# A change to a kernel

A Trainium2 kernel in raw Bass. Each change is traced through the code before it is run; then its result is given, and at the end why.

## The inputs

From the reference program:

~~~python
kernel_name = 'mk_conv_attn_hybrid_d2_conv_nhwc256_r4_418cd7'
~~~

The reference program's inputs, by name, type and shape:

~~~text
x: float32 [32, 56, 56, 64]
L0_conv_kernel: float32 [3, 3, 64, 64]
L1_attn_Wk: float32 [64, 64]
L1_attn_bk: float32 [64]
L1_attn_Wq: float32 [64, 64]
L1_attn_bq: float32 [64]
L1_attn_Wv: float32 [64, 64]
L1_attn_bv: float32 [64]
L1_attn_Wr: float32 [64, 64]
L1_attn_br: float32 [64]
L1_ffn_Wg: float32 [64, 8]
L1_ffn_bg: float32 [8]
L1_ffn_W1: float32 [8, 64, 256]
L1_ffn_b1: float32 [8, 256]
L1_ffn_W2: float32 [8, 256, 64]
L1_ffn_b2: float32 [8, 64]
~~~

## The kernel

This version passes the check below. Parts that the changes do not touch are left out, as marked.

~~~python
from contextlib import ExitStack
import concourse.bass as bass
from concourse import mybir
F32 = mybir.dt.float32
I32 = mybir.dt.int32
U32 = mybir.dt.uint32
ALU = mybir.AluOpType
ACT = mybir.ActivationFunctionType
AX = mybir.AxisListType
IMAGES, HW, C = 32, 56, 64
PAIRS = IMAGES // 2
TOKENS = HW * HW
ALL = IMAGES * TOKENS
J = TOKENS // 64
NB = 7
JB = J // NB
BL = JB * 64
ROWS = HW // NB
TQ, TR = 112, 28
LC = 112
CH = BL // LC
NCH = NB * CH
PADW, PADH = HW + 2, HW + 1
E, HID = 8, 256
EPS = 1e-5
CONV_EPS = 0.001
GROUPS = 64 // 8
NEG = -3.0e38
CLASSES = E * (E - 1) // 2
BLK = 512
BT = BLK // 128
RW = 132
COL_X, COL_W, COL_ID = C, 2 * C, 2 * C + 2
NOWHERE = 0xFFFFFF
OPENED = -(-2 * TOKENS // BLK)
NO_BLOCK = CLASSES + OPENED * PAIRS
FIRST_TURN = 5
PER_TURN = 12
BLOCKS = ALL // BLK + CLASSES
TURNS = PAIRS + 2
TAIL0 = PER_TURN * (TURNS - FIRST_TURN)
TAIL = BLOCKS - TAIL0
RING = 4
SLOTS = 256
assert SLOTS >= BLOCKS + 2
assert PER_TURN % RING == 0 and TAIL % RING == 0
EARLY, QUEUED = 7, 2
def guaranteed(pairs):
    return -((CLASSES * (BLK - 1) - pairs * 2 * TOKENS) // BLK)
for turn_ in range(FIRST_TURN, TURNS):
    taken = PER_TURN * (turn_ - FIRST_TURN)
    assert guaranteed(turn_ - 2) >= taken + EARLY + 2
    assert guaranteed(turn_ - 1) >= taken + PER_TURN + 2
SPAN = 170
GUESS = float(0x5f3759df - 0x400000 + 0x40000000)
def plan():
    steps = []
    def at(slot, name, *args, behind=0):
        behind += int(slot // SPAN)
        steps.append((round(slot % SPAN, 3), len(steps), name, args, behind))
    w = SPAN / PER_TURN
    for i in range(PER_TURN):
        for dt, part in BLOCK_STEPS:
            at(i * w + dt * w, part, i)
    at(0, "clear")
    for k in range(14):
        at(4 + 1.3 * (k % 7) + 32 * (k // 7), "tx", k // 7, k % 7)
        if k % 7 in (3, 6):
            at(4 + 1.3 * (k % 7) + 32 * (k // 7) + 0.5, "raw_free", k // 7, k % 7 // 6)
    for k in range(8):
        at(15 + 32 * (k // 4) + 1.5 * (k % 4), "stats", k // 4, k % 4)
    at(54, "gs")
    at(55, "gs_end")
    for r in range(4):
        at(59 + 2 * r, "norm", r)
    for b in range(NB):
        at(76 + 12 * b, "cv", b)
    at(120, "tok")
    at(125, "ids", behind=1)
    for b in range(NB):
        at(1 + 2.6 * b, "yt", b, behind=1)
        at(3 + 2.6 * b, "ln_m", 0, b, behind=1)
        s = 36 + 1.3 * b
        at(s, "ln_x", 0, b, behind=1)
        at(s + 0.4, "ln_sq", 0, b, behind=1)
        at(s + 2.0, "ln_v", 0, b, behind=1)
    at(47.5, "ln_r", 0, behind=1)
    for b in range(NB):
        s = 51.5 + 3.3 * b
        at(s, "ln_c", 0, b, behind=1)
        at(s + 1, "k", b, behind=1)
        at(s + 1.4, "qv", b, 0, behind=1)
        at(s + 1.9, "qv", b, 1, behind=1)
        at(s + 3.5, "qs", b, behind=1)
    at(76.1, "kmax", behind=1)
    at(76.2, "exp", behind=1)
    for b in range(NB):
        at(80 + 1.2 * b, "kt", b, behind=1)
        at(83 + 1.6 * b, "qn", b, behind=1)
        if b < NB - 1:
            at(82.5 + 1.2 * (b if b < NB - 2 else NB - 1), "cx", b, behind=1)
    at(81, "ksum", behind=1)
    at(91, "m", behind=1)
    for b in range(NB):
        s = 92 + 2.3 * b
        at(s, "qb", b, behind=1)
        at(s + 2, "out", b, behind=1)
        at(s + 3, "ln_m", 1, b, behind=1)
        at(s + 3.5, "ln_x", 1, b, behind=1)
        at(s + 3.9, "ln_sq", 1, b, behind=1)
        at(s + 6, "ln_v", 1, b, behind=1)
    at(114, "ln_r", 1, behind=1)
    for b in range(NB):
        s = 118 + 2 * b
        at(s, "ln_c", 1, b, behind=1)
        at(s + 1.5, "xg", b, behind=1)
        at(s + 4, "lg", b, behind=1)
    s = 170
    at(s, "gate_a", behind=1)
    at(s + 5, "gate_e", behind=1)
    at(s + 6, "route_a", behind=1)
    at(s + 15, "rt", behind=1)
    at(s + 15.5, "gate_b", behind=1)
    at(s + 17, "route_b", behind=1)
    at(s + 31, "queue_a", behind=1)
    at(s + 34, "qt", behind=1)
    at(s + 36, "queue_b", behind=1)
    at(s + 30, "sorted", behind=1)
    for j in range(J):
        at(s + 30.5 + 1.25 * j, "sc", j, behind=1)
    steps.sort(key=lambda x: (x[0], x[1]))
    return [(name, args, behind) for _, _, name, args, behind in steps]
BLOCK_STEPS = ((0.0, "b_h0"), (0.08, "b_ev"), (0.16, "b_h1"), (0.32, "b_xt"), (0.48, "b_y0"), (0.64, "b_yt"),
               (0.66, "b_ld"), (0.8, "b_y1"), (0.95, "b_sc"))
BLOCK_KINDS = tuple(name for _, name in BLOCK_STEPS)
SCHEDULE = plan()
PRE_KINDS = ("tx", "gs", "cv", "yt", "k", "qv", "qb", "kt", "cx", "m", "out", "xg", "lg", "rt", "qt")
FILLS = [(s[0],) + s[1] for s in SCHEDULE if s[0] in PRE_KINDS]
BEHIND = {(s[0],) + s[1]: s[2] for s in SCHEDULE if s[0] in PRE_KINDS}
LAST_FILL = ("qt", "end")
FULL = max(BEHIND.values())
TURN_FILLS = [[f for f in FILLS if 0 <= t - BEHIND[f] < PAIRS] for t in range(TURNS)]
TURN_FILLS[-1].append(LAST_FILL)
BEHIND[LAST_FILL] = TURNS - PAIRS
FILLS_BEFORE = [sum(len(f) for f in TURN_FILLS[:t]) for t in range(TURNS)]
assert FULL < FIRST_TURN and len(FILLS) % 2 == 0 and FILLS_BEFORE[FULL] % 2 == 0, (len(FILLS), FILLS_BEFORE)
GATE_A, ROUTE_A, GATE_B, ROUTE_B = 12, 8, 8, 20
QUEUE_A, QUEUE_B, LAST_A = 11, 1, 3
NG = GATE_A + ROUTE_A + GATE_B + ROUTE_B + QUEUE_A + QUEUE_B
GATE_AT = {"gate_a": 0, "route_a": GATE_A, "gate_b": GATE_A + ROUTE_A, "route_b": GATE_A + ROUTE_A + GATE_B,
           "queue_a": NG - QUEUE_A - QUEUE_B, "queue_b": NG - QUEUE_B, "last_a": NG, "last_q": NG + LAST_A,
           "last_b": NG + LAST_A + QUEUE_A}
GATE_LEN = {"gate_a": GATE_A, "route_a": ROUTE_A, "gate_b": GATE_B, "route_b": ROUTE_B, "queue_a": QUEUE_A,
            "queue_b": QUEUE_B, "last_a": LAST_A, "last_q": QUEUE_A, "last_b": QUEUE_B}
def build_program(nc, x, conv, Wk, bk, Wq, bq, Wv, bv, Wr, br, Wg, bg, W1, b1, W2, b2, out):
    ctx = ExitStack()
    with ctx:
        def sb(name, shape, dt=F32):
            return ctx.enter_context(nc.sbuf_tensor(name, shape, dt))
        def sem(name):
            return ctx.enter_context(nc.semaphore(name))
        rows = nc.dram_tensor("rows", ((NO_BLOCK + 1) * BLK, RW), F32)
        w1x = nc.dram_tensor("w1x", (E * C, HID + 1), F32)
        w2x = nc.dram_tensor("w2x", (E * 128, 2 * C + 2), F32)
        x_tok = sb("x_tok", [128, J, C])
        raw = sb("raw", [128, TR, 128])
        xpad = sb("xpad", [128, 2, PADH, PADW])
        QT = sb("QT", [128, NCH, 128])
        VT = sb("VT", [128, NCH, 128])
        KT = sb("KT", [128, 2, CH, 128])
        conv_y = sb("conv_y", [128, TOKENS])
        xc = conv_y[:, :].rearrange("p (j c) -> p j c", c=C)
        spare = QT[:, :, :].rearrange("p h k -> p (h k)")
        one_hot = spare[:, 0:CLASSES * J].rearrange("p (c j) -> p c j", j=J)
        rank = spare[:, CLASSES * J:2 * CLASSES * J + 1]
        q_m = spare[:, 0:8 * CLASSES].rearrange("p (k h c) -> p k h c", k=4, h=2)
        tri = spare[:, 0:CLASSES].unsqueeze(1)
        lg_t, lg_rest, lg = (spare[:, o:o + J * E].rearrange("p (j e) -> p j e", e=E)
                         for o in (0, J * E, 2 * CLASSES * J + 1))
        keys = sb("keys", [128, TOKENS])
        R = sb("R", [128, J, RW])
        ln_x = sb("ln_x", [128, 2, JB, C])
        ln_sq = sb("ln_sq", [128, JB, C])
        lnv = sb("lnv", [128, 4, J])
        Q = sb("Q", [128, 2, BL])
        q_max = sb("q_max", [LC, CH * 16])
        q_sum = sb("q_sum", [LC, 2, CH * 16])
        xgT = sb("xgT", [128, 2, BT * 128])
        g = sb("g", [128, 10, J])
        cnt = sb("cnt", [128, CLASSES])
        place_at = sb("place_at", [128, J], U32)
        cls = sb("cls", [128, 7, CLASSES])
        cls_i = sb("cls_i", [128, 3, CLASSES], I32)
        opened = sb("opened", [128, 1])
        q_col = sb("q_col", [128, 2, 4])
        queue = sb("queue", [33, SLOTS], I32)
        q_pair, q_base = queue[0:2, :], queue[32:33, :]
        xb = sb("xb", [128, RING, BT, RW])
        w1b = sb("w1b", [128, RING, HID + 1])
        w2b = sb("w2b", [128, RING, 2, 2 * C + 2])
        xts = sb("xts", [128, 2, BLK])
        h_sb = sb("h_sb", [128, 2, 2, 2, BLK])
        y_sb = sb("y_sb", [128, 2, BLK])
        y_w = sb("y_w", [128, BT, 2, C])
        o_sb = sb("o_sb", [128, 2, BT, C])
        filler = sb("filler", [128, RW])
        conv_w = sb("conv_w", [128, 6, C])
        WT4 = sb("WT4", [128, 4, 128])
        Wg2 = sb("Wg2", [128, 2, E])
        ident = sb("ident", [128, 128])
        before = sb("before", [128, 128])
        ones = sb("ones", [128, 128])
        head_mask = sb("head_mask", [128, 128])
        pair_mean = sb("pair_mean", [128, 128])
        pair_diff = sb("pair_diff", [128, 128])
        ctx_m = sb("ctx_m", [128, 128])
        mix = ctx_m
        bq_sb = sb("bq_sb", [LC, 128])
        mix_bv = sb("mix_bv", [128, 128])
        bkr = sb("bkr", [128, 3])
        bg_sb = sb("bg_sb", [128, E])
        rev = sb("rev", [128, E])
        class_row = sb("class_row", [128, CLASSES])
        pair_row = sb("pair_row", [128, 2, CLASSES])
        slot_row = sb("slot_row", [128, 2, CLASSES])
        slot_col = sb("slot_col", [128, 2])
        step_id = sb("step_id", [128, 1], I32)
        bns = sb("bns", [128, 2, NB, 6])
        gn = sb("gn", [128, 20])
        kst = sb("kst", [128, NB])
        kred = sb("kred", [128, 3])
        w1_raw = keys[:, 0:E * (HID + 1)].rearrange("p (e m) -> p e m", e=E)
        w2_raw = keys[:, 2056:2056 + E * (2 * C + 2)].rearrange("p (e m) -> p e m", e=E)
        w_raw = conv_y[:, 0:512].rearrange("p (w m) -> p w m", w=4)
        conv_raw = conv_y[:, 512:512 + 384].rearrange("p (w m) -> p w m", w=6)
        conv_abs = conv_y[:, 896:896 + 384].rearrange("p (w m) -> p w m", w=6)
        bv_mask = conv_y[:, 1280:1408]
        psum = ctx.enter_context(nc.psum_tensor("psum", [128, 8, 512], F32))
        HB0, PRE0, YB, TB = 0, 4, 6, 7
        def sems(names):
            return {name: sem(name) for name in names.split()}
        S = sems("weights_loaded consts_pool consts_dve weights_t tables_stored "
                 "x_loaded raw_loaded00 raw_loaded01 raw_loaded10 raw_loaded11 "
                 "pre_full0 pre_full1 pre_free0 pre_free1 "
                 "gn_dve norm_act mean_dve centred_dve var_dve rsqrt_dve normed_dve ln_act v_act qs_dve kmax_dve exp_act "
                 "qmul_pool ctx_dve "
                 "xn_act loading gate_dve ids_pool gate_act sorting scattered cleared queue_end "
                 "rows_in0 rows_in1 rows_in2 rows_in3 w_in0 w_in1 w_in2 w_in3 "
                 "xt_full xt_free h_full h_ready y_full y_free yt_full yt_free o_ready o_step "
                 "o_begun o_stored0 o_stored1")
        PER = dict(x_loaded=16, raw_loaded00=32, raw_loaded01=32, raw_loaded10=32, raw_loaded11=32,
                   gn_dve=19, norm_act=4, mean_dve=2 * NB, centred_dve=2 * NB, var_dve=2 * NB, rsqrt_dve=24,
                   normed_dve=2 * NB, ln_act=2 * NB, v_act=2 * NB,
                   qs_dve=4 * NB, kmax_dve=2, exp_act=2, qmul_pool=NB, ctx_dve=1,
                   gate_dve=NG, cleared=16, xn_act=NB, ids_pool=1, gate_act=1, scattered=16 * J)
        def at(name, n, c):
            value = n * PER[name] + max(c, 0)
            return S[name], max(value, 0) if isinstance(value, int) else value
        def place(n, fill):
            turn = n + BEHIND[fill]
            if isinstance(turn, int):
                k = FILLS_BEFORE[turn] + TURN_FILLS[turn].index(fill)
                return k % 2, k // 2
            k = FILLS.index(fill)
            return k % 2, turn * (len(FILLS) // 2) + (FILLS_BEFORE[FULL] - FULL * len(FILLS)) // 2 + k // 2
        def bank_of(n, *fill):
            return psum[:, PRE0 + place(n, fill)[0], :]
        def filled(n, *fill):
            if isinstance(n, int) and n < 0:
                return S["pre_full0"], 0
            bank, before_ = place(n, fill)
            return S[f"pre_full{bank}"], before_ + 1
        def empty(n, *fill):
            bank, before_ = place(n, fill)
            return S[f"pre_free{bank}"], before_
        def emptied(n, *fill):
            if isinstance(n, int) and n < 0:
                return S["pre_free0"], 0
            bank, before_ = place(n, fill)
            return S[f"pre_free{bank}"], before_ + 1
        def drained(n, *fills, by=None):
            last = {}
            for fill in sorted(fills, key=lambda f: (BEHIND[f], FILLS.index(f))):
                bank, before_ = place(n, fill)
                last[bank] = before_ + 1
            return [(S[f"pre_free{bank}"], value) for bank, value in last.items()
                    if by is None or place(n, by)[0] != bank]
        def latest(kind, n, steps):
            last = {}
            for offset, fill in sorted(steps, key=lambda s: (s[0] + BEHIND[s[1]], FILLS.index(s[1]))):
                if not (isinstance(n, int) and n + offset < 0):
                    bank, before_ = place(n + offset, fill)
                    last[bank] = before_ + 1
            return [(S[f"{kind}{bank}"], value) for bank, value in last.items()]
        def all_filled(n, *steps):
            return latest("pre_full", n, steps)
        def all_drained(n, *steps):
            return latest("pre_free", n, steps)
        def pre_free(n, fill):
            return S[f"pre_free{place(n, fill)[0]}"]
        def block_at(q4, i):
            return q4 + i // RING, i % RING
        def blocks_done(name, block, per=1, more=0):
            q4, i = block
            value = q4 * (RING * per) + (i * per + more)
            return S[name], max(value, 0) if isinstance(value, int) else value
        def ring_done(name, block, ring, per):
            q4, i = block
            value = q4 * (RING // ring * per) + (i // ring + 1) * per
            return S[f"{name}{i % ring}"], max(value, 0) if isinstance(value, int) else value
# ... lines 311 to 313 left out
            def turn(n, blocks):
                for name, args, behind in SCHEDULE:
                    if name in BLOCK_KINDS:
                        if blocks and blk is not None:
                            blk(name, *block_at(turn_block(n), args[0]), n, args[0])
                    elif not isinstance(n, int) or 0 <= n - behind < PAIRS:
                        pre(n - behind, name, *args)
# ... lines 321 to 338 left out
        LAST = block_at(BLOCKS // RING, -1)
        def turn_block(n):
            return (n - FIRST_TURN) * (PER_TURN // RING)
        block = ctx.enter_context(nc.Block())
        @block.sync
        def _(sp):
            def row(n):
                return n if isinstance(n, int) else bass.ds(n, 1)
            def pre(n, name, *a):
# ... lines 348 to 362 left out
                if name == "raw_free":
                    i, part = a
                    if i == 0 or not isinstance(n, int) or n + 1 < PAIRS:
                        sp.wait_ge(*filled(n, "tx", i, 3 if part == 0 else 6))
                        sp.sem_inc(S["loading"], 1)
                        load_raw(n + i, 1 - i, part)
            def clear(first, blocks):
                if isinstance(first, int):
                    dst = rows[first * BLK:(first + blocks) * BLK, :]
                else:
                    dst = rows[bass.ds(first * BLK, blocks * BLK), :]
                sp.dma_start(dst.rearrange("(k p) w -> p k w", p=128),
                             filler[:, :].unsqueeze(1).to_broadcast([128, blocks * BT, RW])).then_inc(S["cleared"], 16)
            def load_raw(n, i, part):
                src = xp[row(n), i]
                if not isinstance(n, int):
                    src = src.rearrange("o m -> (o m)")
                r = slice(16 * part, min(16 * part + 16, TR))
                body = src.rearrange("(q r c) -> q r c", q=TQ, r=TR)
                loaded = S[f"raw_loaded{i}{part}"]
                sp.dma_start(raw[0:TQ, r, 64:128], body[:, r]).then_inc(loaded, 16)
                sp.dma_start(raw[2:TQ, r, 0:64], body[0:TQ - 2, r]).then_inc(loaded, 16)
            def load_tok(n):
                src = xp[row(n)]
                if not isinstance(n, int):
                    src = src.rearrange("o i m -> (o i) m")
                src = src.rearrange("i (p j c) -> (i p) j c", p=64, c=C)
                sp.dma_start(x_tok[:, :, :], src).then_inc(S["x_loaded"], 16)
            def load_block(q4, i):
                r = i
                k = q4 * RING + i
                one = slice(k, k + 1) if isinstance(k, int) else bass.ds(k, 1)
                first = sp.value_load(q_base[0:1, one], min_val=0, max_val=NO_BLOCK * BLK)
                src = rows[bass.ds(first, BLK), :].rearrange("(p t) w -> p t w", t=BT)
                sp.dma_start(xb[:, r, :, :], src).then_inc(S[f"rows_in{r}"], 16)
                for half in range(2):
                    e = sp.value_load(q_pair[half:half + 1, one], min_val=0, max_val=E - 1)
                    sp.dma_start(w1b[64 * half:64 * half + 64, r, :], w1x[bass.ds(e * C, C), :]) \
                        .then_inc(S[f"w_in{r}"], 16)
                    sp.dma_start(w2b[:, r, half, :], w2x[bass.ds(e * 128, 128), :]).then_inc(S[f"w_in{r}"], 16)
            def begin():
                sp.wait_ge(S["tables_stored"], 32)
                sp.wait_ge(*emptied(FIRST_TURN - 3, "qt"))
                sp.wait_ge(*at("scattered", FIRST_TURN - 2, 0))
                load_block(0, 0)
                load_block(0, 1)
            def blk(name, q4, i, n, slot):
                if name != "b_ld":
                    return
                if n is not None and slot in (0, EARLY):
                    sp.wait_ge(*at("scattered", n - 2 if slot == 0 else n - 1, 0))
                    sp.sem_inc(S["loading"], 1)
                if n is not None and slot == QUEUED:
                    sp.wait_ge(*emptied(n - 2, "qt"))
                    sp.sem_inc(S["loading"], 1)
                if isinstance(n, int) and n == TURNS - 1 and slot == PER_TURN - 1:
                    sp.wait_ge(S["queue_end"], 1)
                if not (isinstance(q4, int) and q4 == 0 and i < 2):
# ... lines 421 to 423 left out
            def end():
                sp.wait_ge(*ring_done("o_stored", block_at(*LAST), 2, 16 * BT))
                sp.wait_ge(*ring_done("o_stored", block_at(LAST[0], LAST[1] - 1), 2, 16 * BT))
                for r in (0, 1):
                    sp.wait_ge(S[f"rows_in{r}"], 16 * (BLOCKS // RING + 1))
                    sp.wait_ge(S[f"w_in{r}"], 64 * (BLOCKS // RING + 1))
# ... lines 430 to 433 left out
            def const(ins):
                nonlocal count
                count += 1
                ins.then_inc(S["consts_pool"], 1)
                pool.wait_ge(S["consts_pool"], count)
# ... lines 439 to 493 left out
            def scatter_out(q4, i):
                pool.wait_ge(*blocks_done("o_ready", (q4, i), 1, 1))
                pool.sem_inc(S["o_begun"], 1)
                for t in range(BT):
                    pool.indirect_dma_start(
                        out_rows, bass.IndirectOffsetOnAxis(ap=xb[:, i, t, COL_ID:COL_ID + 1].bitcast(U32), axis=0),
                        o_sb[:, i % 2, t, :], None, bounds_check=ALL - 1, oob_is_err=False) \
                        .then_inc(S[f"o_stored{i % 2}"], 16)
            def blk(name, q4, i, n, slot):
                if name == "b_sc" and not (isinstance(q4, int) and q4 == 0 and i == 0):
                    scatter_out(*block_at(q4, i - 1))
            turns(pool, pre, blk, None, None, lambda: scatter_out(*LAST))
        @block.scalar
        def _(act):
            loads = 0
            def load(dst, src):
                nonlocal loads
                act.dma_start(dst, src, allow_slow_non_contiguous=True).then_inc(S["weights_loaded"], 16)
                loads += 1
# ... lines 513 to 532 left out
            def pre(n, name, *a):
# ... lines 534 to 548 left out
                elif name == "norm":
                    act.wait_ge(*at("gn_dve", n, 19))
                    r = a[0]
                    for i in range(2):
                        scale, shift = gn[:, 14 + i:15 + i], gn[:, 16 + i:17 + i]
                        for h in ((slice(0, 128),) if r > 0 else (slice(64, 128), slice(0, 64))):
                            part = xpad[h, i, 14 * r + int(r == 0 and h.start == 0):14 * r + 14, 1:1 + HW]
                            ins = act.activation(part, part, ACT.Identity, bias=shift[h, :], scale=scale[h, :])
                    ins.then_inc(S["norm_act"], 1)
                elif name == "qv":
                    b, half = a
                    act.wait_ge(*filled(n, name, b, half))
                    part = bank_of(n, name, b, half)[0:LC, :].rearrange("p (c w m) -> p c w m", c=2, w=2)
                    c0 = CH * b + 2 * half
                    act.copy(VT[0:LC, c0:c0 + 2, :], part[:, :, 1, :]).then_inc(S["v_act"], 1)
                elif name == "kt":
                    b = a[0]
# ... lines 566 to 615 left out
            def gelu(q4, i, q):
                for e in range(2):
                    if e == 0:
                        act.wait_ge(*blocks_done("h_full", (q4, i), 2, q + 1))
                        act.wait_ge(*blocks_done("y_full", block_at(q4, i - 2), 1, 1))
                        act.wait_ge(*ring_done("w_in", (q4, i), RING, 64))
                    act.activation(h_sb[:, i % 2, e, q, :], psum[:, HB0 + 2 * q + e, :], ACT.Gelu,
                                   bias=w2b[:, i, e, 2 * C + q:2 * C + q + 1]).then_inc(S["h_ready"], 1)
            def evacuate(q4, i):
                act.wait_ge(*blocks_done("y_full", (q4, i), 1, 1))
                act.wait_ge(*blocks_done("yt_full", block_at(q4, i - 2), 1, 1))
                act.activation(y_sb[:, i % 2, :], psum[:, YB, :], ACT.Identity,
                               bias=w1b[:, i, HID:HID + 1]).then_inc(S["y_free"], 1)
            def turned(q4, i):
                act.wait_ge(*blocks_done("xt_full", (q4, i), 1, 1))
                act.wait_ge(*blocks_done("h_full", block_at(q4, i - 2), 2, 2))
                act.copy(xts[0:C, i % 2, :], psum[COL_X:COL_W, TB, :])
                act.copy(xts[C:128, i % 2, :], psum[COL_X:COL_W, TB, :]).then_inc(S["xt_free"], 1)
            def blk(name, q4, i, n, slot):
                if name in ("b_h0", "b_h1"):
                    gelu(q4, i, int(name[-1]))
                elif name == "b_ev" and not (isinstance(q4, int) and q4 == 0 and i == 0):
                    evacuate(*block_at(q4, i - 1))
                elif name == "b_xt":
                    turned(*block_at(q4, i + 1))
# ... lines 641 to 644 left out
            def prepare_weights():
                pe.wait_ge(S["weights_loaded"], 16 * WEIGHT_LOADS)
                for w in range(4):
                    ins = pe.transpose(psum[:, 0, 128 * w:128 * w + 128], w_raw[:, w, :], ident[:, :])
                ins.then_inc(S["weights_t"], 1)
                pe.wait_ge(S["consts_dve"], DVE_CONSTS - 1)
                pe.matmul(psum[:, 0, 0:128], bv_mask, WT4[:, 3, :], start=True, stop=True).then_inc(S["weights_t"], 1)
                pe.wait_ge(S["consts_dve"], DVE_CONSTS)
# ... lines 653 to 758 left out
            def hidden(q4, i, q):
                if q == 0:
                    pe.wait_ge(*ring_done("w_in", (q4, i), RING, 64))
                    pe.wait_ge(*blocks_done("xt_free", (q4, i), 1, 1))
                pe.wait_ge(*blocks_done("h_ready", block_at(q4, i - 1), 4, 2 * q + 2))
                for e in range(2):
                    h = slice(64 * e, 64 * e + 64)
                    ins = pe.matmul(psum[:, HB0 + 2 * q + e, :], w1b[h, i, 128 * q:128 * q + 128], xts[h, i % 2, :],
                                    start=True, stop=True)
                ins.then_inc(S["h_full"], 1)
            def outputs(q4, i, q):
                pe.wait_ge(*blocks_done("h_ready", (q4, i), 4, 2 * q + 2))
                if q == 0:
                    pe.wait_ge(*blocks_done("y_free", block_at(q4, i - 1), 1, 1))
                for e in range(2):
                    ins = pe.matmul(psum[64 * e:64 * e + 64, YB, :], w2b[:, i, e, C * q:C * q + C],
                                    h_sb[:, i % 2, e, q, :], start=(q == 0), stop=(q == 1))
                if q == 1:
                    ins.then_inc(S["y_full"], 1)
            def turn_in(q4, i):
                pe.wait_ge(*ring_done("rows_in", (q4, i), RING, 16))
                pe.wait_ge(*blocks_done("yt_free", block_at(q4, i - 3), 1, 1))
                for t in range(BT):
                    ins = pe.transpose(psum[:, TB, 128 * t:128 * t + 128], xb[:, i, t, 0:COL_W], ident[:, :])
                ins.then_inc(S["xt_full"], 1)
            def turn_out(q4, i, last=False):
                pe.wait_ge(*blocks_done("y_free", (q4, i), 1, 1))
                pe.wait_ge(*blocks_done("xt_free", (q4, i), 1, 3))
                for t in range(BT):
                    ins = pe.transpose(psum[:, TB, 128 * t:128 * t + 128], y_sb[:, i % 2, 128 * t:128 * t + 128],
                                       ident[:, :])
                ins.then_inc(S["yt_full"], 1)
            def blk(name, q4, i, n, slot):
                if name in ("b_h0", "b_h1"):
                    hidden(q4, i, int(name[-1]))
                elif name in ("b_y0", "b_y1"):
                    outputs(q4, i, int(name[-1]))
                elif name == "b_xt":
                    turn_in(*block_at(q4, i + 1))
                elif name == "b_yt" and not (isinstance(q4, int) and q4 == 0 and i == 0):
                    turn_out(*block_at(q4, i - 1))
            def end():
                q4, i = LAST
                pe.wait_ge(*blocks_done("y_free", LAST, 1, 1))
                pe.wait_ge(*blocks_done("yt_free", block_at(q4, i - 1), 1, 1))
                pe.wait_ge(*blocks_done("xt_free", LAST, 1, 2))
                for t in range(BT):
                    ins = pe.transpose(psum[:, TB, 128 * t:128 * t + 128], y_sb[:, i % 2, 128 * t:128 * t + 128],
                                       ident[:, :])
                ins.then_inc(S["yt_full"], 1)
            def finish_queue():
                pre(PAIRS - 1, "qt", "end")
            turns(pe, pre, blk, lambda: turn_in(0, 0), finish_queue, end)
        @block.vector
        def _(dve):
            count = 0
            def const(ins, hold=True):
                nonlocal count
                count += 1
                ins.then_inc(S["consts_dve"], 1)
                if hold:
                    dve.wait_ge(S["consts_dve"], count)
# ... lines 821 to 854 left out
            def rsqrt(done, v, y, t):
                done(dve.tensor_scalar(y.bitcast(I32), v.bitcast(I32), 1, None, ALU.logical_shift_right))
                done(dve.tensor_scalar(y.bitcast(I32), y.bitcast(I32), -1.0, GUESS, ALU.mult, ALU.add))
                for _ in range(3):
                    done(dve.tensor_tensor(t, y, y, ALU.mult))
                    done(dve.tensor_tensor(t, t, v, ALU.mult))
                    done(dve.scalar_tensor_tensor(y, t, 1.5, y, ALU.add, ALU.mult))
# ... lines 862 to 880 left out
                    def done(ins):
                        nonlocal steps
                        steps += 1
                        ins.then_inc(S["rsqrt_dve"], 1)
                        dve.wait_ge(*at("rsqrt_dve", n, steps))
# ... lines 886 to 901 left out
            def gate(n, name):
                steps = GATE_AT[name]
                last = name.startswith("last")
                def done(ins):
                    nonlocal steps
                    steps += 1
                    ins.then_inc(S["gate_dve"], 1)
                    dve.wait_ge(*at("gate_dve", n, steps))
                def each(k):
                    return g[:, k, :].unsqueeze(2).to_broadcast([128, J, E])
# ... lines 912 to 917 left out
                def per_token(v):
                    return v.unsqueeze(2).to_broadcast([128, CLASSES, J])
                def per_slot(v):
                    return v.unsqueeze(1).to_broadcast([128, 2, CLASSES])
# ... lines 922 to 1004 left out
                elif name in ("queue_b", "last_b"):
# ... lines 1006 to 1008 left out
                    if last:
                        dve.wait_ge(*ring_done("w_in", block_at(turn_block(TURNS - 1), PER_TURN), RING, 64))
                    elif not isinstance(n, int) or n + 2 >= FIRST_TURN:
                        dve.wait_ge(*ring_done("w_in", block_at(turn_block(n + 2), QUEUED + 1), RING, 64))
                    done(dve.tensor_tensor(q_pair[:, :], q_pair[:, :], src[0:2, 256:256 + SLOTS], ALU.add))
                    ins = dve.scalar_tensor_tensor(q_base[:, :], src[0:1, 0:SLOTS], float(BLK), q_base[:, :],
# ... lines 1015 to 1020 left out
            def pre(n, name, *a):
# ... lines 1022 to 1056 left out
                    def done(ins):
                        nonlocal steps
                        steps += 1
                        ins.then_inc(S["gn_dve"], 1)
                        dve.wait_ge(*at("gn_dve", n, steps))
# ... lines 1062 to 1082 left out
                elif name == "qv":
                    b, half = a
                    dve.wait_ge(*filled(n, name, b, half))
                    src = bank_of(n, name, b, half)
                    part = src[0:LC, :].rearrange("p (c w m) -> p c w m", c=2, w=2)
                    c0 = CH * b + 2 * half
                    dve.wait_ge(*at("v_act", n, 2 * b + half + 1))
                    dve.tensor_tensor(QT[0:LC, c0:c0 + 2, :], part[:, :, 0, :],
                                      bq_sb[:, :].unsqueeze(1).to_broadcast([LC, 2, 128]), ALU.add) \
                        .then_inc(pre_free(n, fill), 1)
# ... lines 1093 to 1165 left out
            def blk(name, q4, i, n, slot):
                if name == "b_yt" and not (isinstance(q4, int) and q4 == 0 and i == 0):
                    combine(*block_at(q4, i - 1))
            def finish_queue():
                for name in ("last_a", "last_q", "last_b"):
                    gate(PAIRS - 1, name)
            turns(dve, pre, blk, None, finish_queue, lambda: combine(*LAST))
WEIGHT_LOADS = 2 * 10 + 2 + 2 + 4
POOL_CONSTS = 2 + 3 + 10 + 2 + 4 + 2 + 2
DVE_CONSTS = 3 + E + 6 + 3 * (E - 1) + 3 + 6 + 3
_INS = ['x', 'L0_conv_kernel', 'L1_attn_Wk', 'L1_attn_bk', 'L1_attn_Wq', 'L1_attn_bq', 'L1_attn_Wv', 'L1_attn_bv',
        'L1_attn_Wr', 'L1_attn_br', 'L1_ffn_Wg', 'L1_ffn_bg', 'L1_ffn_W1', 'L1_ffn_b1', 'L1_ffn_W2', 'L1_ffn_b2']
def kernel(**inputs):
# ... lines 1179 to 1184 left out
    for name in _INS:
        a = np.ascontiguousarray(inputs[name])
        arrays[f"in_{name}"] = a
        args.append(nc.dram_tensor(f"in_{name}", a.shape, mb.dt.from_np(a.dtype), kind="ExternalInput").ap())
    args.append(nc.dram_tensor("out_0", (IMAGES, HW, HW, C), mb.dt.float32, kind="ExternalOutput").ap())
# ... lines 1190 to 1193 left out
~~~

## The check

Each version is built for the chip and then run in the instruction-level simulator with its race detector on. The run must end, and the outputs must be finite and agree with the reference within bounds. A version can fail by a data race, a semaphore race, a deadlock, NaN or inf, wrong values, a read of memory that it has not written, or a refusal by the build. The simulator fills memory that was never written with NaN and refuses most reads of bytes that still belong to an earlier tile.

## Change 1, to the kernel above

~~~diff
--- before.py
+++ after.py
@@ -58,10 +58,10 @@
     def at(slot, name, *args, behind=0):
         behind += int(slot // SPAN)
         steps.append((round(slot % SPAN, 3), len(steps), name, args, behind))
-    w = SPAN / PER_TURN
+    starts = [8.5 * i for i in range(7)] + [59.5 + 22.1 * i for i in range(6)]
     for i in range(PER_TURN):
         for dt, part in BLOCK_STEPS:
-            at(i * w + dt * w, part, i)
+            at(starts[i] + dt * (starts[i + 1] - starts[i]), part, i)
     at(0, "clear")
     for k in range(14):
         at(4 + 1.3 * (k % 7) + 32 * (k // 7), "tx", k // 7, k % 7)
~~~

### Trace

1. The diff has one hunk, in `plan()`. It removes `w = SPAN / PER_TURN` and adds `starts`. Block i's nine steps (`b_h0` to `b_sc`) move from `i*w + dt*w` to `starts[i] + dt*(starts[i+1]-starts[i])`. No buffer, shape, bank or semaphore name changes. What changes is where block steps stand among pre steps in `SCHEDULE`, which every engine walks through `turn`.

2. Is the list long enough? It has 7 + 6 = 13 entries: 0, 8.5, ..., 51, then 59.5, 81.6, 103.7, 125.8, 147.9, 170. `starts[12]` exists. The last block's `b_sc` lands at 147.9 + 0.95*22.1 = 168.9, below 170, so no block step gains a `behind`. `w` is not used again in the printed part of `plan()`. The pre fills keep their times, so the `FILLS` order and the assert on its parity stand. The build gets past this.

3. New times of `b_ld` (dt 0.66): slot 0 at 5.61, slot 1 at 14.11, slot 2 at 22.61, slot 3 at 31.11, slot 7 at 74.09. The old ones were 9.35, 23.5, 37.7, 51.9 and 108.5.

4. The slot 7 wait: `EARLY` makes SP wait for `at("scattered", n - 1, 0)`, that is images up to n-2. Those `sc` steps stand at 200.5 + 1.25j, so behind 2, slots 30.5 to 90.5 of turn n. SP now reaches the wait at 74.09, before Pool's last scatter. PE first needs block 9 at `b_xt` of slot 8, 81.6 + 0.32*22.1 = 88.67. Pool's `b_sc` of slot 7 (80.5) needs block 6 only, combined at DVE's `b_yt` of slot 7 (73.6). No printed line makes Pool need PE past 88.67 before 90.5. The bodies of Pool's `sc` and `qn` are left out, so this place stays open but shows no cycle.

5. The slot 2 wait: `QUEUED` makes SP run `sp.wait_ge(*emptied(n - 2, "qt"))` in its `b_ld`. Where is that `qt`? `at(s + 34, "qt")` with s = 170 and behind=1 gives 204, so slot 34 with behind 2. Image n-2's `qt` is issued by PE in this same turn n at slot 34, and its bank is released by DVE's `queue_b` at slot 36. Before the change SP came to the wait at 37.7, behind both. Now it comes at 22.61, ahead of both. That alone only stalls SP; the question is whether PE needs SP before slot 34.

6. Which block does slot 2 load? The load line itself falls in the omitted 421 to 423. Printed lines fix it: `begin` loads blocks 0 and 1, and `end` expects `BLOCKS // RING + 1` loads for r = 0 and 1, which is BLOCKS + 2 loads, so slot i loads block i+2. `queue_b` waits for `w_in` of block `QUEUED + 1` = 3, the last load before slot 2, which agrees. Slot 2 therefore loads block 4.

7. PE order in turn 5, the first with blocks: `b_xt` of slot 3 stands at 25.5 + 0.32*8.5 = 28.22 and calls `turn_in(*block_at(q4, i + 1))`, block 4. Its first line is `pe.wait_ge(*ring_done("rows_in", ...))`: q4 = 1, i = 0, value 1*1 + 1 loads, 32 on `rows_in0`. Only block 0 has raised it, to 16. PE stops at 28.22, before `qt` at 34. In the old schedule that `b_xt` stood at 42.5 + 4.5 = 47.0, past both `qt` and `b_ld` of slot 2.

8. Closing the ring: PE needs block 4's rows; SP issues them after `emptied(3, "qt")`; that count needs DVE's `queue_b` for image 3, which reads the bank PE fills with `qt`; PE has not issued it. Could another increment of that `pre_free` bank let SP through? Each bank's count is the number of fills emptied, PE fills in `SCHEDULE` order, and `qt` plus everything behind 28.22 is unfilled, so the count stays short. PE's instructions are walked in program order, so `qt` cannot overtake. The cycle holds on every schedule.

9. Does anything fail earlier? In turns 0 to 4 no block steps are issued, so their order is unchanged. In turn 5 slot 0 waits for images up to 2, scattered in turn 4; slots 0 and 1 load blocks 2 and 3 normally. The buffer waits (`yt_free`, `xt_free`, `y_free`) count blocks and travel with the block steps, so no race appears ahead of the stop.

10. Forecast: PE, SP and DVE wait on each other in turn 5, between `b_ld` of slot 2 and `qt`. This is certain, and it ranks above the open place at slot 7, which is never reached. The run should hang.

Verdict before the run: it deadlocks (chance of passing: 3 in 100).

### Result

The version deadlocked.

~~~text
DeadlockException: Deadlock detected!
simulate(): machine quiescent with 5 timeline(s) still parked — deadlock:
  Core 0: PE waits for SP, SP waits for ACT, ACT waits for PE.
  The program has branches, so an instruction said to be still to come may never run.
  Core 0: PE is stuck at I-13145 (EventSemaphore, just before kernel.py:782): rows_in0 (Sem137) is 16 and must be >= 32. SP I-429 (DMACopy, kernel.py:397) would add 16, but comes 6 instructions after I-413, where SP is stuck; 15 more instructions would add to it.
  Core 0: SP is stuck at I-413 (EventSemaphore, just before kernel.py:395): pre_free1 (Sem113) is 205 and must be >= 206. ACT I-8205 (TensorCopy, kernel.py:580) would add 1, but comes 17 instructions after I-8179, where ACT is stuck; 170 more instructions would add to it.
  Core 0: ACT is stuck at I-8179 (EventSemaphore, just before kernel.py:632): xt_full (Sem145) is 4 and must be >= 5. PE I-13149 (Matmult, kernel.py:782) would add 1, but comes 4 instructions after I-13145, where PE is stuck; 60 more instructions would add to it.
  Core 0: PL is stuck at I-5373 (EventSemaphore, just before kernel.py:498): o_ready (Sem153) is 2 and must be >= 3. DVE I-19727 (TensorTensor, kernel.py:1164) would add 1, but comes 4 instructions after I-19721, where DVE is stuck; 61 more instructions would add to it.
  Core 0: DVE is stuck at I-19721 (EventSemaphore, just before kernel.py:1158): yt_full (Sem151) is 2 and must be >= 3. PE I-13159 (Matmult, kernel.py:788) would add 1, but comes 12 instructions after I-13145, where PE is stuck; 61 more instructions would add to it.
~~~

## Trying a fix

Steps 5 to 8 found this ring. PE waits for rows_in0 at 32 but has 16; SP, stuck at pre_free1 205 of 206, is the one to load block 4; ACT waits for xt_full 5, behind PE. A repair must put the queue wait after slots 34 and 36. QUEUED = 4 does so and keeps starts.

~~~diff
--- before.py
+++ after.py
@@ -45,5 +45,5 @@
 assert SLOTS >= BLOCKS + 2
 assert PER_TURN % RING == 0 and TAIL % RING == 0
-EARLY, QUEUED = 7, 2
+EARLY, QUEUED = 7, 4
 def guaranteed(pairs):
     return -((CLASSES * (BLK - 1) - pairs * 2 * TOKENS) // BLK)
~~~

The wait moves to b_ld of block slot 4, at 39.61. queue_b at 36 now waits for block 5, loaded at 31.11, so neither waits forward. Slots 2 and 3 load blocks 4 and 5 from the older queue; the assert with EARLY guarantees 9 blocks. Open risks are the slot 7 wait at 74.09 against scatters up to 90.5, and left-out waits that may depend on the order of these steps. A pass is likelier than not. Chance of passing: 77 in 100.

The patched version passed the check.

The run confirms that the ring is gone and nothing behind it fails in the simulator; the patched version was not run on a chip. The patch cures the fault and keeps `starts`. It also turns an order round: blocks 4 and 5 were loaded after `queue_b` in the passing kernel, and now `queue_b` waits for their loads, which read the older queue. "must put the queue wait after slots 34 and 36" is too strong: slot 3 waits at 31.11, but PE needs block 5 only at 36.72, behind `qt`; not run.

## Why change 1 failed

The deciding rule comes from the code: each engine meets its waits in its own program order, so these semaphores would hang a chip too (not run). A wait ahead of its producer only stalls, unless the producer's engine, or one that it waits for, needs the work behind that wait before the producer can be issued. In the passing kernel the `QUEUED` wait at 37.7 and slot 3's `b_xt` at 47.0 both stood behind `qt` at 34, which protected these lines.

The trace in hindsight. Steps 5 to 8 decided it. Steps 5, 8 and 10 name DVE as the third engine, and the message names ACT. The two do not conflict: I-8205 is one of many instructions that would add to the bank's count, while the release of `qt` must follow `queue_b`, since SP reads the queue that it writes. The line that makes the release is left out, and both ACT and DVE are parked behind PE. Step 6 inferred the omitted load line; SP I-429, still to come behind I-413, agrees with it. Step 4's open slot 7 place rested on left-out bodies; the patched version keeps `EARLY` at 7 and ends in the simulator.

To carry over. When steps are moved in a static schedule shared by all engines, recompute the time of every wait that moves with them, also one keyed to a step number. Then check that no engine that must still act before the wait can pass comes first to a step that needs the work behind that wait.
